# A change to a kernel

A Trainium2 kernel in raw Bass. Each change is traced through the code before it is run; then its result is given, and at the end why.

## The inputs

From the reference program:

~~~python
kernel_name = 'mk_sandwich_d2_jaxref_r8_cc8d99'
~~~

The reference program's inputs, by name, type and shape:

~~~text
L0_attn_hidden_states: float32 [2, 512, 512]
L0_attn_Wq: float32 [4096, 512]
L0_attn_Wk: float32 [1024, 512]
L0_attn_Wv: float32 [1024, 512]
L0_attn_Wo: float32 [512, 4096]
L0_ffn_lora_A: float32 [8, 16, 512]
L0_ffn_lora_B: float32 [8, 512, 16]
L0_ffn_W: float32 [512, 512]
L0_ffn_bias: float32 [512]
L0_ffn_lora_weights: float32 [8]
L1_attn_Wq: float32 [512, 4096]
L1_attn_bq: float32 [4096]
L1_attn_Wk: float32 [512, 4096]
L1_attn_bk: float32 [4096]
L1_attn_Wv: float32 [512, 4096]
L1_attn_bv: float32 [4096]
L1_attn_Wo: float32 [4096, 512]
L1_attn_bo: float32 [512]
L1_attn_gq: float32 [128]
L1_attn_gk: float32 [128]
L1_ffn_w1: float32 [1376, 512]
L1_ffn_w3: float32 [1376, 512]
L1_ffn_w2: float32 [512, 1376]
L1_ffn_lora_A1: float32 [16, 512]
L1_ffn_lora_B1: float32 [1376, 16]
L1_ffn_lora_A3: float32 [16, 512]
L1_ffn_lora_B3: float32 [1376, 16]
L1_ffn_lora_A2: float32 [16, 1376]
L1_ffn_lora_B2: float32 [512, 16]
~~~

## The kernel

This version passes the check below. Parts that the changes do not touch are left out, as marked.

~~~python
from contextlib import ExitStack
import concourse.bass as bass
from concourse import mybir
ALU = mybir.AluOpType
ACT = mybir.ActivationFunctionType
AXX = mybir.AxisListType.X
F32 = mybir.dt.float32
F32R = mybir.dt.float32r
P = 128
B, S, D = 2, 512, 512
T = B * S
TT = T // P
TB = S // P
C = D // P
HD = 128
NH = 32
GH = 4
NG = NH // GH
SLOTS = GH * B
TILES = SLOTS * TB
# ... lines 21 to 28 left out
TURN, EVAC, PV, OUT = 2, 3, 7, 8
TAIL = OUT + TILES
def steps_of(*items):
    by = {}
    for step, item in sorted(items, key=lambda x: x[0]):
        by.setdefault(step, []).append(item)
    return by
def in_order(by):
    return [x for step in sorted(by) for x in by[step]]
FIRST_BANK0 = [("k", 0), ("v", 0), ("vt", 0), ("q", 0)]
# ... lines 39 to 58 left out
QK = ("q", "k")
def any_use(x):
    return True
def of_qk(x):
# ... lines 63 to 65 left out
class Before:
    def __init__(self, first_bank, first_work):
        self.order, self.work_order = first_bank, first_work
    def done(self, x, kind=any_use):
        return sum(map(kind, self.order[:self.order.index(x) + 1]))
    def parity(self, x, kind=any_use):
        return (self.done(x, kind) - kind(x)) % 2
    def work_done(self, x):
        return self.work_order.index(x) + 1
class Body:
    def __init__(self, i, first, last, bank, bank_next, work, work_next, before):
        self.i, self.first, self.last = i, first, last
        self.bank_at = steps_of(*bank, *([] if last else bank_next))
        self.work_at = steps_of(*work, *([] if last else work_next))
        self.order = in_order(self.bank_at)
        self.work_order = in_order(self.work_at)
        self.whole = in_order(steps_of(*bank, *bank_next))
        self.n_work = len(work) + len(work_next)
        self.before = before
        self.next_work = {x for _, x in work_next}
        self.prev = before if first else Body(i - 1, True, False, bank, bank_next, work, work_next, before)
    def start(self, kind=any_use):
        return self.i * sum(map(kind, self.whole)) + sum(map(kind, self.before.order))
    def done(self, x, kind=any_use):
        return self.start(kind) + sum(map(kind, self.order[:self.order.index(x) + 1]))
    def parity(self, x, kind=any_use):
        return sum(map(kind, self.order[:self.order.index(x)])) % 2
# ... lines 93 to 96 left out
    def uses(self, n):
# ... lines 98 to 100 left out
    def lagged(self, n, of=TILES):
        return n < of and (n >= 0 or not self.first)
    def steps(self):
        return range(TAIL if self.last else TILES)
    def slot_at(self, n, lag):
        slot, t = divmod(n - lag, TB)
        return slot if t == 0 and self.lagged(slot, SLOTS) else None
def wait_past(engine, sem, m, per, count):
    if m.first and not (isinstance(count, int) and count > 0):
        return
    engine.wait_ge(sem, m.i * per + count)
class Split:
    def __init__(self, hi, lo):
        self.hi, self.lo = hi, lo
    def __getitem__(self, at):
        return Split(self.hi[at], self.lo[at])
    @property
    def passes(self):
        return self.hi, self.lo
def product(nc, out, left, right, first=True, last=True):
    nc.tensor.matmul(out, left.hi, right.lo, start=first, stop=False, skip_group_check=True)
    nc.tensor.matmul(out, left.lo, right.hi, start=False, stop=False, skip_group_check=True)
    return nc.tensor.matmul(out, left.hi, right.hi, start=False, stop=last, skip_group_check=True)
def rest(engine, out, full, hi):
    return engine.tensor_tensor(out, full, hi.bitcast(F32), ALU.subtract)
class Program:
    def __init__(self, nc, a):
        self.nc, self.a = nc, a
    def sb(self, ctx, name, shape, dt=F32):
        return ctx.enter_context(self.nc.sbuf_tensor(name, shape, dt))
    def split(self, ctx, name, shape):
        return Split(self.sb(ctx, name + "_hi", shape, F32R), self.sb(ctx, name + "_lo", shape, F32R))
# ... lines 133 to 136 left out
    def banks(self, ctx, name, n):
        return [ctx.enter_context(self.nc.psum_tensor(f"{name}{i}", [P, 512], F32)) for i in range(n)]
    def sem(self, ctx, name):
        return ctx.enter_context(self.nc.semaphore(name))
class RowNorms:
    def __init__(self, p, ctx, ctx0, name, rounds, half):
        self.half = half
        self.stats = p.sb(ctx, f"{name}_stats", [P, rounds, TT, 6])
        self.mean_var = p.sb(ctx, f"{name}_mean_var", [P, rounds, TT, 2])
        self.var = p.sb(ctx, f"{name}_var", [P, rounds, TT])
        self.rstd = p.sb(ctx, f"{name}_rstd", [P, rounds, TT])
        self.bias = p.sb(ctx, f"{name}_bias", [P, rounds, TT])
        sems = lambda what: [p.sem(ctx0, f"{name}_{what}{r}") for r in range(rounds)]
        self.measured, self.rooted, self.biased, self.normed = map(sems, "measured rooted biased normed".split())
    def sums(self, dve, r, t, rows):
        dve.bn_stats(self.stats[:, r, t], rows).then_inc(self.measured[r], 1)
    def spread(self, dve, *tiles):
        for r, t in tiles:
            dve.wait_ge(self.measured[r], 3 * t + 1)
            dve.bn_aggr(self.mean_var[:, r, t], self.stats[:, r, t]).then_inc(self.measured[r], 1)
        for r, t in tiles:
            dve.wait_ge(self.measured[r], 3 * t + 2)
            dve.tensor_scalar(self.var[:, r, t:t + 1], self.mean_var[:, r, t, 1:2], LN_EPS, None, ALU.add)\
                .then_inc(self.measured[r], 1)
    def root(self, pool, r, t):
        pool.wait_ge(self.measured[r], 3 * t + 3)
        pool.tensor_tensor(self.rstd[:, r, t:t + 1], self.var[:, r, t:t + 1], self.half[:, 0:1], ALU.pow)\
            .then_inc(self.rooted[r], 1)
    def center(self, dve, r, t):
        dve.wait_ge(self.rooted[r], t + 1)
        dve.scalar_tensor_tensor(self.bias[:, r, t:t + 1], self.mean_var[:, r, t, 0:1], -1.0,
                                 self.rstd[:, r, t:t + 1], ALU.mult, ALU.mult).then_inc(self.biased[r], 1)
    def scaled(self, act, r, t, out, rows):
# ... lines 170 to 175 stand in the diff
    L = f"l{layer}"
    tables = ((BANK0, BANK0_NEXT, WORK0, WORK0_NEXT, Before(FIRST_BANK0, FIRST_WORK0)) if causal
              else (BANK1, BANK1_NEXT, WORK1, WORK1_NEXT, Before(FIRST_BANK1, FIRST_WORK1)))
    before = tables[-1]
    HI = ("vt",) if causal else ("v", "tq", "tk")
    def of_hi(x):
        return x[0] in HI
    width = [(t + 1) * P if causal else S for t in range(TB)]
    with ExitStack() as ctx:
        sb = lambda n, s, dt=F32: p.sb(ctx, f"{L}_{n}", s, dt)
        split = lambda n, s: p.split(ctx, f"{L}_{n}", s)
        sem = lambda n: p.sem(ctx0, f"{L}_{n}")
        score = p.banks(ctx, f"{L}_score", 2)
        turned = p.banks(ctx, f"{L}_turned", 2)
        pv_bank, = p.banks(ctx, f"{L}_pv", 1)
        out_bank, = p.banks(ctx, f"{L}_out", 1)
        general = p.banks(ctx, f"{L}_general", 2)
        NPR = 4
        probs = sb("probs", [P, NPR, S])
        probsT = split("probsT", [P, TB, S])
        qT = split("qT", [P, 2, S])
        kT = split("kT", [P, 2, S])
        oT = split("oT", [P, S])
        w_out = split("w_out", [P, 2, D])
        stage = sb("stage", [P, 2, 512])
        negtop = sb("negtop", [P, TILES])
        total = sb("total", [P, TILES])
        inv = sb("inv", [P, TILES])
        s_score, s_negtop, s_exp, s_inv, s_norm, s_turn, s_turn_hi, s_turn_lo = map(
            sem, "score negtop exp inv norm turn turn_hi turn_lo".split())
        s_pv, s_o_hi, s_o_lo, s_out, s_added = map(sem, "pv o_hi o_lo out added".split())
        s_bank, s_bank_hi, s_free = map(sem, "bank bank_hi bank_free".split())
        s_stage = [sem("stage_even"), sem("stage_odd")]
        s_w_hi, s_w = sem("w_hi"), sem("w")
        s_const, s_zero = sem("const"), sem("zero")
        if causal:
            trig = sb("trig", [P, 4, S])
            mask_raw = sb("mask_raw", [P, P])
            mask = sb("mask", [P, P], F32R)
            ident_r = sb("ident_r", [P, P], F32R)
            s_mask = sem("mask")
            rope = sb("rope", [P, 2, 2, S])
            v_turn = sb("v_turn", [P, S])
            v = split("v", [P, B, TB * HD])
            w_q = split("w_q", [P, 2, C * HD])
            w_k = split("w_k", [P, C * HD])
            w_v = split("w_v", [P, C * HD])
            z = rope[:, 1]
            norms = RowNorms(p, ctx, ctx0, "first_norm", 1, half)
            s_x, s_x_turn, s_x_hi, s_x_lo = [sem("x_in0"), sem("x_in1")], sem("x_turn"), sem("x_hi"), sem("x_lo")
            s_rope_swap, s_rope_sin, s_rope_add, s_rope_hi, s_rope_lo = map(
                sem, "rope_swap rope_sin rope_add rope_hi rope_lo".split())
        else:
            y = sb("y", [P, B, 2, TB, GH * HD])
            v = split("v", [P, TB, GH * HD])
            w_q = split("w_q", [P, C, GH * HD])
            w_k = split("w_k", [P, C, GH * HD])
            w_v = split("w_v", [P, C, GH * HD])
# ... lines 234 to 240 left out
            s_sq, s_var, s_rrms, s_yn, s_gain = map(sem, "sq var rrms yn gain".split())
            s_bq, s_bk, s_bv, s_bo = map(sem, "bq bk bv bo".split())
        def w_dest(x):
            kind, j = x
            if kind == "wo":
                return w_out[:, j % 2]
            w = {"wq": w_q, "wk": w_k, "wv": w_v}[kind]
            if causal:
                return w[:, j % 2] if kind == "wq" else w[:, :]
            return w[:, j]
        def w_source(x, group):
            kind, j = x
            if kind == "wo" or (causal and kind == "wq"):
                return a[f"{L}_{kind}"][group * GH + j % GH]
            return a[f"{L}_{kind}"][group] if causal else a[f"{L}_{kind}"][group * C + j]
# ... lines 256 to 258 left out
        def loop(engine, body):
            body(Body(0, True, False, *tables))
            with engine.Fori(1, NG - 1) as i:
                body(Body(i, False, False, *tables))
            body(Body(NG - 1, False, True, *tables))
        block = ctx.enter_context(nc.Block())
        AHEAD, WEIGHTS_AT = 2, 6
        def columns(t):
            return slice(t * P, (t + 1) * P)
        def x_turned(t):
            return turned[t % 2][:].rearrange("p (c t) -> p c t", c=C)
        @block.sync
        def _(sp):
            if causal:
                for b in range(B):
                    rows = slice(b * TB, (b + 1) * TB)
                    sp.dma_start(acc[:, rows], x_rows[:, rows]).then_inc(s_x[b], 16)
            def load(k, group, x, free):
                if free is not None:
                    sp.wait_ge(s_w, free)
                sp.dma_start(stage[:, k % 2], w_source(x, group)).then_inc(s_stage[k % 2], 16)
            for k, x in enumerate(before.work_order):
                load(k, 0, x, k - 1 if k >= 2 else None)
                if k == 1 and causal:
                    sp.dma_start(trig[:], a["trig"]).then_inc(s_const, 16)
                    sp.dma_start(mask_raw[:], a["mask"]).then_inc(s_const, 16)
                if k == 1 and not causal:
                    sp.dma_start(b_qk[:, 0], a["l1_bq"][0:1].to_broadcast([P, GH * HD])).then_inc(s_bq, 16)
                    sp.dma_start(b_qk[:, 1], a["l1_bk"][0:1].to_broadcast([P, GH * HD])).then_inc(s_bk, 16)
                    sp.dma_start(gains[:, 0:1], a["l1_gq"]).then_inc(s_const, 16)
                    sp.dma_start(gains[:, 1:2], a["l1_gk"]).then_inc(s_const, 16)
                    sp.dma_start(b_v_all[:], a["l1_bv"]).then_inc(s_const, 16)
                    sp.dma_start(acc[:, 0], a["l1_bo"].to_broadcast([P, D])).then_inc(s_bo, 16)
            def body(m):
# ... lines 293 to 306 left out
        def _(pe):
            def bank_use(x, m, part=range(C)):
# ... lines 309 to 311 left out
                bank = general[m.parity(x)]
# ... lines 313 to 325 left out
                elif causal:
                    w = {"q": ("wq", x[1]), "k": ("wk", 0), "v": ("wv", 0)}[kind]
                    if 0 in part:
                        own = m is before or x not in (("q", 1), ("k", 1), ("v", 1))
                        pe.wait_ge(s_w, (m if own else m.prev).work_done(w))
                    batch = x[1] // GH if kind == "q" else x[1]
# ... lines 332 to 345 left out
            def halves(x, n):
                return causal and x[0] != "vt" and n > 0
# ... lines 348 to 458 left out
            def rope_swap(x, m):
                r, count = m.parity(x, of_qk), m.done(x, of_qk)
                act.wait_ge(s_bank, m.done(x))
                if m is not before:
                    act.wait_ge(s_rope_add, count - 2)
                bank, h = general[m.parity(x)], HD // 2
                act.activation(rope[0:h, r, 1], bank[h:HD, :], ACT.Copy)
                act.activation(rope[h:HD, r, 1], bank[0:h, :], ACT.Copy).then_inc(s_rope_swap, 1)
            def rope_hi(x, m):
                act.wait_ge(s_rope_add, m.done(x, of_qk))
                to = qT.hi[:, x[1] % 2] if x[0] == "q" else kT.hi[:, x[1]]
                act.activation(to, rope[:, m.parity(x, of_qk), 0], ACT.Copy).then_inc(s_rope_hi, 1)
# ... lines 471 to 507 left out
            def exponentials(m, n):
                t = n % TB
                act.wait_ge(s_negtop, m.i * TILES + n + 1)
                wait_past(act, s_turn, m, TILES, n - NPR + 1)
                act.activation(probs[:, n % NPR, 0:width[t]], score[n % 2][:, 0:width[t]], ACT.Exp,
                               bias=negtop[:, n:n + 1], accum_out=total[:, n:n + 1]).then_inc(s_exp, 1)
# ... lines 514 to 555 left out
        def _(dve):
            def bank_use(x, m):
# ... lines 558 to 562 left out
                if causal and kind in QK:
# ... lines 564 to 568 left out
                    last = dve.tensor_tensor(rope[:, r, 0], bank[:], trig[:, 2 * (kind == "q")], ALU.mult)
# ... lines 570 to 577 left out
                elif kind == "tk":
                    last = dve.scalar_tensor_tensor(kT.lo[:, x[1] % 2], bank[:], gains[:, 2:3],
                                                    kT.hi[:, x[1] % 2].bitcast(F32), ALU.mult, ALU.subtract)
                else:
# ... lines 582 to 584 left out
                    last = dve.tensor_tensor(y[:, x[1], r, x[2]], bank[:], b_qk[:, r], ALU.add)
# ... lines 586 to 632 left out
            def add_rows(m, j):
                slot, t = divmod(j % TILES, TB)
                row = slot // GH * TB + t
                wait_past(dve, s_out, m, TILES, j + 1)
                dve.tensor_tensor(acc[:, row], out_of(m, j)[:], acc[:, row], ALU.add).then_inc(s_added, 1)
# ... lines 638 to 674 left out
            def work(x, m, k):
                w0 = m.work_start() if m is not before else 0
                pool.wait_ge(s_w_hi, w0 + k + 1)
                rest(pool, w_dest(x).lo, stage[:, k % 2], w_dest(x).hi).then_inc(s_w, 1)
            def rope_add(x, m):
                r, count = m.parity(x, of_qk), m.done(x, of_qk)
                pool.wait_ge(s_rope_swap, count)
                pool.tensor_tensor(rope[:, r, 1], rope[:, r, 1], trig[:, 2 * (x[0] == "q") + 1], ALU.mult)\
                    .then_inc(s_rope_sin, 1)
                pool.wait_ge(s_rope_sin, count)
                pool.wait_ge(s_free, m.done(x))
                pool.tensor_tensor(rope[:, r, 0], rope[:, r, 0], rope[:, r, 1], ALU.add).then_inc(s_rope_add, 1)
            def rope_lo(x, m):
                r = m.parity(x, of_qk)
                pool.wait_ge(s_rope_hi, m.done(x, of_qk))
                hi, lo = (qT.hi[:, x[1] % 2], qT.lo[:, x[1] % 2]) if x[0] == "q" else (kT.hi[:, x[1]], kT.lo[:, x[1]])
                rest(pool, lo, rope[:, r, 0], hi).then_inc(s_rope_lo, 1)
# ... lines 692 to 744 left out
def linear_phase(p, ctx0, xT, acc, ident, half, x_rows, kept):
    nc, a = p.nc, p.a
    NR = 8 * RK
    ATTN, LIN_IN, LIN_OUT, NEXT_IN = range(4)
    AT = {"attn": 0, "add": 1, "lin_in": 2, "turn": 3, "rows": 4, "take": 5, "lin_out": 6, "add_out": 7,
          "next_in": 8, "turn_next": 9}
    WEIGHTS_AT = 2
    with ExitStack() as ctx:
        sb = lambda n, s, dt=F32: p.sb(ctx, f"lin_{n}", s, dt)
        split = lambda n, s: p.split(ctx, f"lin_{n}", s)
        sem = lambda n: p.sem(ctx0, f"lin_{n}")
        x = sb("x", [P, TT, D])
        z, z_next = sb("z", [P, 2, D]), sb("z_next", [P, 2, D])
        w_raw, a_raw, b_raw = sb("w_raw", [P, C, D]), sb("a_raw", [NR, D]), sb("b_raw", [NR, D])
        mix, bias, whole = sb("mix", [NR, 1]), sb("bias", [P, D]), sb("whole", [P, C, D])
        la, lb, w = split("la", [NR, D]), split("lb", [NR, D]), split("w", [P, C, D])
        merge, rows = p.banks(ctx, "lin_merge", 2), p.banks(ctx, "lin_rows", 2)
        turned, turned_next = p.banks(ctx, "lin_turned", 2), p.banks(ctx, "lin_turned_next", 2)
        norms = RowNorms(p, ctx, ctx0, "lin_norm", 4, half)
        s_x = [sem("x_in0"), sem("x_in1")]
        s_a, s_b, s_w, s_bias = sem("a_in"), sem("b_in"), sem("w_in"), sem("bias_in")
        s_scaled, s_hi, s_lo, s_merged, s_whole, s_w_hi, s_w_lo, s_rows, s_taken = map(
            sem, "scaled hi lo merged whole w_hi w_lo rows taken".split())
        s_add, s_add_out, s_turn, s_x_hi, s_x_lo, s_turn_next, s_next_hi, s_next_lo, s_kept = map(
            sem, "add add_out turn x_hi x_lo turn_next next_hi next_lo kept".split())
        block = ctx.enter_context(nc.Block())
# ... lines 771 to 775 left out
        steps = range(TT + AT["turn_next"])
# ... lines 777 to 853 left out
                for t in tiles_at(step, "add"):
# ... lines 855 to 893 left out
                for t in tiles_at(step, "rows"):
# ... lines 895 to 933 left out
def swiglu_phase(p, ctx0, xT, xT_words, acc, ident, half, kept, out_rows):
# ... lines 935 to 937 left out
    AT = {"attn": 0, "add": 1, "ffn_in": 2, "turn": 3}
# ... lines 939 to 942 left out
    with ExitStack() as ctx:
        sb = lambda n, s, dt=F32: p.sb(ctx, f"ffn_{n}", s, dt)
        split = lambda n, s: p.split(ctx, f"ffn_{n}", s)
        sem = lambda n: p.sem(ctx0, f"ffn_{n}")
# ... lines 947 to 958 left out
        rows = p.banks(ctx, "ffn_rows", TB)
        norms = RowNorms(p, ctx, ctx0, "ffn_norm", 3, half)
        s_x = [sem("x_in0"), sem("x_in1")]
        s_side = sem("side_in")
        s_tile = [sem("tile_even"), sem("tile_odd")]
        s_raw = [[sem(f"{w}_{k}") for k in ("even", "odd")] for w in ("w1", "w3", "w2")]
        s_tile_hi, s_tile_lo, s_merged, s_whole, s_w_hi, s_w_lo = map(
            sem, "tile_hi tile_lo merged whole w_hi w_lo".split())
        s_h1, s_h3, s_gate, s_gated, s_g_hi, s_g_lo, s_used, s_rows, s_taken = map(
            sem, "h1 h3 gate gated g_hi g_lo used rows taken".split())
        s_add, s_turn, s_x_hi, s_x_lo, s_kept, s_out_add, s_stored = map(
            sem, "add turn x_hi x_lo kept out_add stored".split())
        s_back = [sem("x_back0"), sem("x_back1")]
        block = ctx.enter_context(nc.Block())
        weights = w1, w3, w2
# ... lines 974 to 1149 left out
        def _(dve):
# ... lines 1151 to 1154 left out
            def whole(o):
                for j in range(3):
                    k = 3 * o + j
                    dve.wait_ge(s_raw[j][o % 2], 16 * (o // 2 + 1))
                    dve.wait_ge(s_merged, k + 1)
                    dve.tensor_tensor(raw(j, o), merge[k % 2][:], raw(j, o), ALU.add).then_inc(s_whole, 1)
            def norm_steps(steps):
                for step in steps:
                    if step == SIDE_AT:
                        dve.wait_ge(s_tile_hi, 1)
                        dve.scalar_tensor_tensor(side[32:64], side_raw[32:64], 2.0, side[32:64].bitcast(F32),
                                                 ALU.mult, ALU.subtract).then_inc(s_tile_lo, 1)
# ... lines 1167 to 1179 left out
                    for t in tiles_at(step, "turn"):
                        dve.wait_ge(s_x_hi, t + 1)
                        rest(dve, xT.lo[:, :, cols(t)], by_chunk(rows[t % TB]), xT.hi[:, :, cols(t)])\
                            .then_inc(s_x_lo, 1)
# ... lines 1184 to 1187 left out
            def add_out(t):
                dve.wait_ge(norms.normed[FFN_OUT], t + 1)
                x_t = x_back[t // TB][t % TB]
                dve.tensor_tensor(x_t, x_t, acc[:, t], ALU.add).then_inc(s_out_add, 1)
            norm_steps(FIRST)
            for b in range(B):
                for o in range(HT):
# ... lines 1195 to 1215 left out
                    dve.tensor_tensor(gated[b], h3[:], gate[b], ALU.mult).then_inc(s_gated, 1)
                    dve.wait_ge(s_g_hi, n + 1)
                    rest(dve, gT.lo[:, n % 2], gated[b], gT.hi[:, n % 2]).then_inc(s_g_lo, 1)
# ... lines 1219 to 1229 left out
        def _(pool):
            def whole_lo(o):
                for j in range(3):
                    pool.wait_ge(s_w_hi, 3 * o + j + 1)
                    rest(pool, weights[j].lo[:, o], raw(j, o), weights[j].hi[:, o]).then_inc(s_w_lo, 1)
            def norm_steps(steps):
                for step in steps:
                    if step == WHOLE_LO_AT:
                        whole_lo(0)
                    for t in tiles_at(step, "add"):
                        pool.wait_ge(s_x[t // TB], 16)
                        pool.wait_ge(norms.normed[ATTN], t + 1)
                        pool.tensor_tensor(x[:, t], x[:, t], acc[:, t], ALU.add).then_inc(s_add, 1)
                    for t in tiles_at(step, "attn"):
                        norms.root(pool, ATTN, t)
                    for t in tiles_at(step, "ffn_in"):
                        norms.root(pool, FFN_IN, t)
            norm_steps(FIRST)
            for o in range(HT):
                if o + 1 < HT:
                    whole_lo(o + 1)
                norm_steps(LATER.get(o, ()))
            for t in range(TT):
                norms.root(pool, FFN_OUT, t)
def build(nc, a, out):
    p = Program(nc, a)
    with ExitStack() as ctx:
        ident = p.sb(ctx, "ident", [P, P])
        half = p.sb(ctx, "half", [P, TB * GH])
        acc = p.sb(ctx, "acc", [P, TT, D])
        xT, xT_words = p.split_and_words(ctx, "xT", [P, C, T])
        made = p.sem(ctx, "made")
        x_rows = a["x"].rearrange("(t p) d -> p t d", p=P)
        out_rows = out.rearrange("(t p) d -> p t d", p=P)
        kept = nc.dram_tensor("x_kept", [T, D], F32, kind="Internal").ap().rearrange("(t p) d -> p t d", p=P)
        with nc.Block() as block:
            @block.gpsimd
            def _(pool):
                pool.memset(ident[:], 0.0).then_inc(made, 1)
                pool.wait_ge(made, 1)
                pool.affine_select(out=ident[:], in_=ident[:], compare_op=ALU.not_equal, fill=1.0, base=0,
# ... lines 1271 to 1277 stand in the diff
def layout(v):
    import numpy as np
    f = {k: np.asarray(x) for k, x in v.items()}
    tall = lambda w, n: w.T.reshape(C, P, n, HD).transpose(2, 1, 0, 3).reshape(n, P, C * HD)
    wide = lambda w: w.reshape(C, P, NG, GH * HD).transpose(2, 0, 1, 3).reshape(NG * C, P, GH * HD)
    inv_freq = (1.0 / np.float32(10000.0) ** (np.arange(0, HD, 2, dtype=np.float32) / np.float32(HD)))
    angle = np.arange(S, dtype=np.float32)[None, :] * inv_freq.astype(np.float32)[:, None]
    c, s = np.cos(angle), np.sin(angle)
    ahead = np.arange(P)[None, :] > np.arange(P)[:, None]
    out = {
        "x": f["L0_attn_hidden_states"].reshape(T, D),
        "l0_wq": tall(f["L0_attn_Wq"], NH), "l0_wk": tall(f["L0_attn_Wk"], NG), "l0_wv": tall(f["L0_attn_Wv"], NG),
        "l0_wo": f["L0_attn_Wo"].T.reshape(NH, HD, D),
        "trig": np.stack([x * k for k in (1.0, SCALE) for x in (np.concatenate([c, c]), np.concatenate([-s, s]))], 1),
        "mask": np.where(ahead, MASKED, 0.0),
        "l0_w": f["L0_ffn_W"].T, "l0_a": f["L0_ffn_lora_A"].reshape(8 * RK, D),
        "l0_b": f["L0_ffn_lora_B"].transpose(0, 2, 1).reshape(8 * RK, D), "l0_bias": f["L0_ffn_bias"].reshape(1, D),
        "l0_mix": f["L0_ffn_lora_weights"].reshape(8, 1),
        "l1_wq": wide(f["L1_attn_Wq"]), "l1_wk": wide(f["L1_attn_Wk"]), "l1_wv": wide(f["L1_attn_Wv"]),
        "l1_wo": f["L1_attn_Wo"].reshape(NH, HD, D),
        "l1_bq": f["L1_attn_bq"].reshape(NG, GH * HD), "l1_bk": f["L1_attn_bk"].reshape(NG, GH * HD),
        "l1_bv": f["L1_attn_bv"].reshape(NH, HD).T, "l1_bo": f["L1_attn_bo"].reshape(1, D),
        "l1_gq": f["L1_attn_gq"].reshape(HD, 1), "l1_gk": f["L1_attn_gk"].reshape(HD, 1),
    }
    def padded(w):
        return np.concatenate([w, np.zeros((w.shape[0], HP - HID), w.dtype)], axis=1)
    def thrice(w):
        three = np.zeros((3, 32, w.shape[1]), w.dtype)
        three[:, :RK] = w
        return three.reshape(96, w.shape[1])
# ... lines 1308 to 1326 left out
~~~

## The check

Each version is built for the chip and then run in the instruction-level simulator with its race detector on. The run must end, and the outputs must be finite and agree with the reference within bounds. A version can fail by a data race, a semaphore race, a deadlock, NaN or inf, wrong values, a read of memory that it has not written, or a refusal by the build. The simulator fills memory that was never written with NaN and refuses most reads of bytes that still belong to an earlier tile. The race detector takes semaphore waits and drains, with what follows from them, as order. Queue order serves between TensorE's matmuls and transposes, except in the row-tile case below; on another engine it does not order a compute instruction's write after an earlier compute instruction's read, whatever the distance. It also counts as data races, when nothing orders them, two engines on one PSUM bank and 32-partition quadrant, reads included; two matmuls from different row tiles of one tiling mode into one bank and quadrant; and two Pool instructions in which different Q7 cores both read or both write the same 16 partitions, the cores being counted from each operand's start partition. A wait on an engine's compute instruction covers its earlier compute instructions. Most reads of SBUF or PSUM bytes last written under another tensor's name are refused, padding included.

## Change 1, to the kernel above

~~~diff
--- before.py
+++ after.py
@@ -170,6 +170,485 @@
         act.wait_ge(self.biased[r], t + 1)
         act.activation(out, rows, ACT.Identity, bias=self.bias[:, r, t:t + 1], scale=self.rstd[:, r, t:t + 1])\
             .then_inc(self.normed[r], 1)
+GROUP_USES = {"q": SLOTS, "pv": SLOTS, "k": B, "v": B, "vt": B}
+class Uses:
+    def __init__(self, at, before):
+        self.at, self.before = at, before
+        self.whole = [x for n, x in sorted((n, x) for n, x in at if n < TILES)]
+        self.late = [x for n, x in at if x[1] < 0]
+class Weights:
+    def __init__(self, at, before):
+        self.at, self.before = at, before
+        self.whole = [x for n, x in sorted(at)]
+class Group:
+    def __init__(self, i, first, last, uses, weights, end):
+        self.i, self.first, self.last = i, first, last
+        self.table, self.weights, self.end = uses, weights, end
+        at = [(n, x) for n, x in uses.at if (x[1] >= 0 or not first) and
+              (n < TILES and x[1] < GROUP_USES[x[0]] if last else n < TILES)]
+        if last:
+            at += [(n + TILES, (x[0], x[1] + GROUP_USES[x[0]])) for n, x in uses.at if x[1] < 0]
+        self.order = [x for n, x in sorted(at)]
+        self.uses_at = steps_of(*at)
+        self.loads_at = steps_of(*[(n, x) for n, x in weights.at if not (last and x[2])])
+        self.loads = in_order(self.loads_at)
+    def start(self, kind=any_use):
+        skipped = 0 if self.first else sum(map(kind, self.table.late))
+        return self.i * sum(map(kind, self.table.whole)) + sum(map(kind, self.table.before)) - skipped
+    def own(self, x):
+        return x in self.order
+    def done(self, x, kind=any_use):
+        if x in self.order:
+            return self.start(kind) + sum(map(kind, self.order[:self.order.index(x) + 1]))
+        if self.first:
+            return sum(map(kind, self.table.before[:self.table.before.index(x) + 1]))
+        whole, earlier = self.table.whole, (x[0], x[1] + GROUP_USES[x[0]])
+        n = whole.index(earlier)
+        assert all(y in whole[:n] for y in self.table.late)
+        return self.start(kind) + sum(map(kind, whole[:n + 1])) - sum(map(kind, whole))
+    def parity(self, x, kind=any_use):
+        fixed = sum(map(kind, self.table.before)) - (0 if self.first else sum(map(kind, self.table.late)))
+        return (fixed + sum(map(kind, self.order[:self.order.index(x)]))) % 2
+    def load_start(self):
+        return self.i * len(self.weights.whole) + len(self.weights.before)
+    def loaded(self, kind, head):
+        if (kind, head, 0) in self.weights.whole:
+            return self.load_start() + self.weights.whole.index((kind, head, 0)) + 1
+        if self.first:
+            return self.weights.before.index((kind, head, 0)) + 1
+        return self.load_start() - len(self.weights.whole) + self.weights.whole.index((kind, head, 1)) + 1
+    def loaded_next(self, kind, head):
+        return self.load_start() + self.weights.whole.index((kind, head, 1)) + 1
+    def lagged(self, n, of=TILES):
+        return n < of and (n >= 0 or not self.first)
+    def steps(self):
+        return range(self.end if self.last else TILES)
+    def slot_at(self, n, lag):
+        slot, t = divmod(n - lag, TB)
+        return slot if t == 0 and self.lagged(slot, SLOTS) else None
+class FirstUses:
+    first = True
+    def __init__(self, order):
+        self.order = order
+    def done(self, x, kind=any_use):
+        return sum(map(kind, self.order[:self.order.index(x) + 1]))
+    def parity(self, x, kind=any_use):
+        return (self.done(x, kind) - kind(x)) % 2
+NORM_LAG, BLOCK_LAG, MOVE_LAG, LAND_LAG, PV_LAG, OUT_LAG = 1, 2, 5, 9, 11, 12
+END0 = TILES + OUT_LAG
+PER_MOVE = TB * TB * 16
+USES0 = ([(4 * s - 4, ("q", s)) for s in range(1, SLOTS + 1)]
+         + [(n, (kind, b)) for b, at in ((1, (6, 9, 14)), (2, (18, 21, 26))) for kind, n in zip(("k", "v", "vt"), at)]
+         + [((4 * s + PV_LAG) % TILES, ("pv", s - SLOTS * (4 * s + PV_LAG >= TILES))) for s in range(SLOTS)])
+LOADS0 = ([(4 * h + 1, ("wo", h, 0)) for h in range(GH)] + [(7, ("wk", 0, 1)), (11, ("wv", 0, 1))]
+          + [(4 * h + 15, ("wq", h, 1)) for h in range(GH)])
+FIRST_LOADS0 = [("wk", 0, 0), ("wv", 0, 0)] + [("wq", h, 0) for h in range(GH)]
+def of_turned(x):
+    return x[0] in ("vt", "pv")
+def grouped_attention(p, ctx0, xT, acc, ident, half, x_rows):
+    nc, a = p.nc, p.a
+    before = FirstUses(FIRST_BANK0)
+    uses, weights = Uses(USES0, FIRST_BANK0), Weights(LOADS0, FIRST_LOADS0)
+    width = [(t + 1) * P for t in range(TB)]
+    with ExitStack() as ctx:
+        sb = lambda n, s, dt=F32: p.sb(ctx, f"l0_{n}", s, dt)
+        split = lambda n, s: p.split(ctx, f"l0_{n}", s)
+        sem = lambda n: p.sem(ctx0, f"l0_{n}")
+        score = p.banks(ctx, "l0_score", 2)
+        out_bank = p.banks(ctx, "l0_out", TB)
+        general = p.banks(ctx, "l0_general", 2)
+        NPR = 4
+        probs = sb("probs", [P, NPR, S])
+        blocks = sb("blocks", [P, 2, TB, TB, P])
+        with ExitStack() as early:
+            moved = p.sb(early, "l0_moved", [P, 2, TB, TB, P])
+        probsT_lo = sb("probsT_lo", [P, 2, TB, TB, P], F32R)
+        probsT_hi = sb("probsT_hi", [P, TB, TB, P], F32R)
+        qT = split("qT", [P, 2, S])
+        kT = split("kT", [P, B, S])
+        oT = split("oT", [P, 2, S])
+        w_out = split("w_out", [P, GH, D])
+        w_q = split("w_q", [P, GH, C * HD])
+        w_k = split("w_k", [P, C * HD])
+        w_v = split("w_v", [P, C * HD])
+        v = split("v", [P, B, TB * HD])
+        v_turn = sb("v_turn", [P, S])
+        w_raw = sb("w_raw", [P, 2, 512])
+        trig = sb("trig", [P, 4, S])
+        mask = sb("mask", [P, S])
+        rope = sb("rope", [P, 2, 2, S])
+        negtop = sb("negtop", [P, TILES])
+        total = sb("total", [P, TILES])
+        inv = sb("inv", [P, TILES])
+        z = rope[:, 1]
+        x_turn = out_bank[0:2]
+        norms = RowNorms(p, ctx, ctx0, "first_norm", 1, half)
+        s_score, s_negtop, s_exp, s_inv, s_norm, s_block = map(sem, "score negtop exp inv norm block".split())
+        s_move = [sem("move_even"), sem("move_odd")]
+        s_land_hi, s_land_lo = sem("land_hi"), sem("land_lo")
+        s_bank, s_bank_hi, s_free, s_out, s_added = map(sem, "bank bank_hi bank_free out added".split())
+        s_raw = [sem("raw_even"), sem("raw_odd")]
+        s_w_hi, s_w = sem("w_hi"), sem("w")
+        s_const, s_zero, s_clear = sem("const"), sem("zero"), sem("clear")
+        s_x, s_x_turn, s_x_hi, s_x_lo = [sem("x_in0"), sem("x_in1")], sem("x_turn"), sem("x_hi"), sem("x_lo")
+        s_rope_swap, s_rope_sin, s_rope_add, s_rope_hi, s_rope_lo = map(
+            sem, "rope_swap rope_sin rope_add rope_hi rope_lo".split())
+        W = {"wq": w_q, "wo": w_out}
+        def w_dest(x):
+            kind, h, _ = x
+            return W[kind][:, h] if kind in W else {"wk": w_k, "wv": w_v}[kind][:, :]
+        def w_source(x, group):
+            kind, h, _ = x
+            return a[f"l0_{kind}"][group * GH + h] if kind in W else a[f"l0_{kind}"][group]
+        def loop(engine, body):
+            body(Group(0, True, False, uses, weights, END0))
+            with engine.Fori(1, NG - 1) as i:
+                body(Group(i, False, False, uses, weights, END0))
+            body(Group(NG - 1, False, True, uses, weights, END0))
+        def columns(t):
+            return slice(t * P, (t + 1) * P)
+        def x_turned(t):
+            return x_turn[t % 2][:].rearrange("p (c t) -> p c t", c=C)
+        def by_quarter(rows):
+            return rows.rearrange("p (g x) -> p g x", g=TB)
+        def by_token(bank):
+            return bank[:].rearrange("p (g t i) -> p t g i", g=TB, t=TB)
+        def tokens(rows):
+            return rows.rearrange("p (t g i) -> p t g i", g=TB, t=TB)
+        def landing_chunks(n, m):
+            for lag, chunks in ((LAND_LAG, (0, 1)), (LAND_LAG + 1, (2, 3))):
+                slot = m.slot_at(n, lag)
+                if slot is not None:
+                    for k in chunks:
+                        yield slot, k
+        AHEAD, WEIGHTS_AT = 2, 6
+        block = ctx.enter_context(nc.Block())
+        @block.sync
+        def _(sp):
+            for b in range(B):
+                rows = slice(b * TB, (b + 1) * TB)
+                sp.dma_start(acc[:, rows], x_rows[:, rows]).then_inc(s_x[b], 16)
+            def load(k, group, x, free):
+                if free is not None:
+                    sp.wait_ge(s_w, free)
+                sp.dma_start(w_raw[:, k % 2], w_source(x, group)).then_inc(s_raw[k % 2], 16)
+            for k, x in enumerate(weights.before):
+                load(k, 0, x, k - 1 if k >= 2 else None)
+                if k == 1:
+                    sp.dma_start(trig[:], a["trig"]).then_inc(s_const, 16)
+                    sp.dma_start(mask[:, S - P:S], a["mask"]).then_inc(s_const, 16)
+            def move(m, slot):
+                wait_past(sp, s_block, m, TILES, TB * (slot + 1))
+                if not (m.first and slot < 2):
+                    sp.wait_ge(s_bank, m.done(("pv", slot - 2)))
+                else:
+                    sp.wait_ge(s_clear, 1)
+                for g in range(TB):
+                    for c in range(TB):
+                        sp.dma_start(moved[32 * c:32 * c + 32, slot % 2, :, g],
+                                     blocks[32 * g:32 * g + 32, slot % 2, :, c]).then_inc(s_move[slot % 2], 16)
+            def body(m):
+                for n in m.steps():
+                    for x in m.loads_at.get(n, []):
+                        k = m.loads.index(x)
+                        load(k, m.i + x[2], x, m.load_start() + k - 1)
+                    slot = m.slot_at(n, MOVE_LAG)
+                    if slot is not None:
+                        move(m, slot)
+            loop(sp, body)
+        @block.tensor
+        def _(pe):
+            def bank_use(x, m, part=range(C)):
+                kind, j = x
+                if 0 in part and (m is not before or m.done(x) > 2):
+                    pe.wait_ge(s_free, m.done(x) - 2)
+                bank = general[m.parity(x)]
+                if kind == "pv":
+                    wait_past(pe, s_land_lo, m, TILES, TB * (j + 1))
+                    b, h = divmod(j % SLOTS, GH)
+                    if h == 0:
+                        pe.wait_ge(s_free, m.done(("vt", b)))
+                    for k in range(TB):
+                        seen = slice(k * 32, P)
+                        right = Split(probsT_hi[:, k, :, seen], probsT_lo[:, j % 2, k, :, seen])
+                        last = product(nc, by_quarter(bank[:])[:, :, seen], v[:, b, k * HD:(k + 1) * HD], right,
+                                       k == 0, k == TB - 1)
+                elif kind == "vt":
+                    pe.wait_ge(s_free, m.done(("v", j)))
+                    for t in range(TB):
+                        last = pe.transpose(bank[:, t * P:(t + 1) * P], v_turn[:, t * P:(t + 1) * P], ident[:])
+                else:
+                    batch, h = divmod(j % SLOTS, GH) if kind == "q" else (j % B, 0)
+                    ahead = m is not before and j >= GROUP_USES[kind]
+                    if 0 in part:
+                        if m is before:
+                            pe.wait_ge(s_w, weights.before.index((f"w{kind}", h, 0)) + 1)
+                        else:
+                            pe.wait_ge(s_w, (m.loaded_next if ahead else m.loaded)(f"w{kind}", h))
+                    left = w_dest((f"w{kind}", h, 0))
+                    for c in part:
+                        last = product(nc, bank[:], left[:, c * HD:(c + 1) * HD],
+                                       xT[:, c, batch * S:(batch + 1) * S], c == 0, c == C - 1)
+                if C - 1 in part:
+                    last.then_inc(s_bank, 1)
+            def halves(x, n):
+                return x[0] in ("q", "k", "v") and n > 0
+            for t in range(TT):
+                pe.wait_ge(norms.normed[0], t + 1)
+                if t >= 2:
+                    pe.wait_ge(s_x_lo, t - 1)
+                for c in range(C):
+                    last = pe.transpose(x_turn[t % 2][:, c * P:(c + 1) * P], z[:, t % 2, c * P:(c + 1) * P], ident[:])
+                last.then_inc(s_x_turn, 1)
+            pe.wait_ge(s_x_lo, TT)
+            for x in before.order:
+                bank_use(x, before)
+            def project(m, slot, t):
+                b, h = divmod(slot, GH)
+                if t == 0:
+                    pe.wait_ge(s_free, m.done(("pv", slot)))
+                    if b >= 0:
+                        pe.wait_ge(s_w, m.loaded("wo", h))
+                if h == 0:
+                    wait_past(pe, s_added, m, B * TB, TB * (b - 1) + t + 1)
+                last = product(nc, out_bank[t][:], oT[:, slot % 2, t * P:(t + 1) * P], w_out[:, h], h == 0, h == GH - 1)
+                last.then_inc(s_out, 1)
+            def body(m):
+                for n in m.steps():
+                    if n < TILES:
+                        slot, t = divmod(n, TB)
+                        if t == 0:
+                            pe.wait_ge(s_rope_lo, m.done(("q", slot), of_qk))
+                        wait_past(pe, s_exp, m, TILES, n - 1)
+                        last = product(nc, score[n % 2][:, 0:width[t]], qT[:, slot % 2, t * P:(t + 1) * P],
+                                       kT[:, slot // GH, 0:width[t]])
+                        last.then_inc(s_score, 1)
+                    if m.lagged(n - OUT_LAG):
+                        project(m, *divmod(n - OUT_LAG, TB))
+                    for x in m.uses_at.get(n, []):
+                        bank_use(x, m, range(C // 2, C) if halves(x, n) else range(C))
+                    for x in m.uses_at.get(n + 1, []):
+                        if n + 1 < TILES and halves(x, n + 1):
+                            bank_use(x, m, range(C // 2))
+            loop(pe, body)
+        @block.scalar
+        def _(act):
+            def work(x, m, k):
+                if m is before:
+                    start = 0
+                else:
+                    start = m.load_start()
+                    kind, h, _ = x
+                    if kind == "wo":
+                        wait_past(act, s_out, m, TILES, TB * (h + GH + 1 - SLOTS))
+                    else:
+                        act.wait_ge(s_bank, m.done(("q", GH + h) if kind == "wq" else (kind[1], 1)))
+                act.wait_ge(s_raw[k % 2], 8 * (start + k - k % 2) + 16)
+                act.activation(w_dest(x).hi, w_raw[:, k % 2], ACT.Copy).then_inc(s_w_hi, 1)
+            def bank_hi(x, m):
+                kind, j = x
+                bank = general[m.parity(x)]
+                act.wait_ge(s_bank, m.done(x))
+                if kind == "vt":
+                    act.activation(v.hi[:, j % B], bank[:], ACT.Copy).then_inc(s_bank_hi, 1)
+                else:
+                    wait_past(act, s_out, m, TILES, TB * (j - 1))
+                    act.activation(tokens(oT.hi[:, j % 2]), by_token(bank), ACT.Copy).then_inc(s_bank_hi, 1)
+            def rope_swap(x, m):
+                r, count = m.parity(x, of_qk), m.done(x, of_qk)
+                act.wait_ge(s_bank, m.done(x))
+                if m is not before:
+                    act.wait_ge(s_rope_add, count - 2)
+                bank, h = general[m.parity(x)], HD // 2
+                act.activation(rope[0:h, r, 1], bank[h:HD, :], ACT.Copy)
+                act.activation(rope[h:HD, r, 1], bank[0:h, :], ACT.Copy).then_inc(s_rope_swap, 1)
+            def rope_hi(x, m):
+                act.wait_ge(s_rope_add, m.done(x, of_qk))
+                to = qT.hi[:, x[1] % 2] if x[0] == "q" else kT.hi[:, x[1] % B]
+                act.activation(to, rope[:, m.parity(x, of_qk), 0], ACT.Copy).then_inc(s_rope_hi, 1)
+            for t in range(TT + 1):
+                if t == WEIGHTS_AT:
+                    for k in range(AHEAD):
+                        work(weights.before[k], before, k)
+                if t < TT:
+                    if t >= 2:
+                        act.wait_ge(s_x_turn, t - 1)
+                    norms.scaled(act, 0, t, z[:, t % 2], acc[:, t])
+                if t >= 1:
+                    act.wait_ge(s_x_turn, t)
+                    act.activation(xT.hi[:, :, columns(t - 1)], x_turned(t - 1), ACT.Copy).then_inc(s_x_hi, 1)
+            for k in range(AHEAD, len(weights.before)):
+                work(weights.before[k], before, k)
+            for x in before.order:
+                if x[0] == "vt":
+                    bank_hi(x, before)
+                elif x[0] in QK:
+                    rope_swap(x, before)
+                    rope_hi(x, before)
+            def exponentials(m, n):
+                t = n % TB
+                act.wait_ge(s_negtop, m.i * TILES + n + 1)
+                wait_past(act, s_block, m, TILES, n - NPR + 1)
+                act.activation(probs[:, n % NPR, 0:width[t]], score[n % 2][:, 0:width[t]], ACT.Exp,
+                               bias=negtop[:, n:n + 1], scale=-1.0, accum_out=total[:, n:n + 1]).then_inc(s_exp, 1)
+            def landed_hi(m, slot, k):
+                if k == 0:
+                    wait_past(act, s_move[slot % 2], m, SLOTS // 2 * PER_MOVE, (slot // 2 + 1) * PER_MOVE)
+                seen = slice(k * 32, P)
+                act.activation(probsT_hi[:, k, :, seen], moved[:, slot % 2, k, :, seen], ACT.Copy)\
+                    .then_inc(s_land_hi, 1)
+            def body(m):
+                for n in m.steps():
+                    if n < TILES:
+                        exponentials(m, n)
+                    for slot, k in landing_chunks(n, m):
+                        landed_hi(m, slot, k)
+                    for x in m.uses_at.get(n - 1, []):
+                        if x[0] in QK:
+                            rope_hi(x, m)
+                    if n == 0 and not m.first:
+                        pass
+                    for x in m.loads_at.get(n, []):
+                        work(x, m, m.loads.index(x))
+                    for x in m.uses_at.get(n, []):
+                        if of_turned(x):
+                            bank_hi(x, m)
+                        elif x[0] in QK:
+                            rope_swap(x, m)
+            loop(act, body)
+        @block.vector
+        def _(dve):
+            def bank_use(x, m):
+                kind, j = x
+                bank = general[m.parity(x)]
+                if of_turned(x):
+                    dve.wait_ge(s_bank_hi, m.done(x, of_turned))
+                else:
+                    dve.wait_ge(s_bank, m.done(x))
+                if kind in QK:
+                    r = m.parity(x, of_qk)
+                    count = m.done(x, of_qk)
+                    if m is not before:
+                        dve.wait_ge(s_rope_lo, count - 2)
+                    dve.wait_ge(s_rope_swap, count)
+                    last = dve.tensor_tensor(rope[:, r, 0], bank[:], trig[:, 2 * (kind == "q")], ALU.mult)
+                elif kind == "v":
+                    last = dve.tensor_copy(v_turn[:], bank[:])
+                elif kind == "vt":
+                    last = rest(dve, v.lo[:, j % B], bank[:], v.hi[:, j % B])
+                else:
+                    last = rest(dve, tokens(oT.lo[:, j % 2]), by_token(bank), tokens(oT.hi[:, j % 2]))
+                last.then_inc(s_free, 1)
+            for t in range(TT + 2):
+                if t < TT:
+                    dve.wait_ge(s_x[t // TB], 16)
+                    norms.sums(dve, 0, t, acc[:, t])
+                    norms.spread(dve, (0, t))
+                    norms.center(dve, 0, t)
+                if t >= 2:
+                    dve.wait_ge(s_x_hi, t - 1)
+                    rest(dve, xT.lo[:, :, columns(t - 2)], x_turned(t - 2), xT.hi[:, :, columns(t - 2)])\
+                        .then_inc(s_x_lo, 1)
+            dve.wait_ge(s_const, 32)
+            for x in before.order:
+                bank_use(x, before)
+            dve.memset(mask[:, 0:S - P], 0.0).then_inc(s_zero, 1)
+            for t in range(TT):
+                last = dve.memset(acc[:, t], 0.0)
+            last.then_inc(s_zero, 1)
+            dve.wait_ge(s_zero, 2)
+            def tops(m, n):
+                w = width[n % TB]
+                dve.wait_ge(s_score, m.i * TILES + n + 1)
+                dve.tensor_tensor_reduce(out=score[n % 2][:, 0:w], in0=score[n % 2][:, 0:w], in1=mask[:, S - w:S],
+                                         scale=-1.0, scalar=3.0e38, op0=ALU.add, op1=ALU.min,
+                                         accum_out=negtop[:, n:n + 1]).then_inc(s_negtop, 1)
+            def turn_blocks(m, n):
+                slot, t = divmod(n, TB)
+                wait_past(dve, s_norm, m, TILES, n + 1)
+                if t == 0:
+                    wait_past(dve, s_move[slot % 2], m, SLOTS // 2 * PER_MOVE, slot // 2 * PER_MOVE)
+                if m.first and n == 0:
+                    dve.wait_ge(s_clear, 1)
+                w = width[t]
+                to = blocks[:, slot % 2].rearrange("p k c x -> p (k c) x")[:, 0:w // 32, 32 * t:32 * t + 32]
+                dve.transpose(to, probs[:, n % NPR, 0:w]).then_inc(s_block, 1)
+            def landed_lo(m, slot, k):
+                wait_past(dve, s_land_hi, m, TILES, TB * slot + k + 1)
+                seen = slice(k * 32, P)
+                rest(dve, probsT_lo[:, slot % 2, k, :, seen], moved[:, slot % 2, k, :, seen], probsT_hi[:, k, :, seen])\
+                    .then_inc(s_land_lo, 1)
+            def add_rows(m, b, t):
+                wait_past(dve, s_out, m, TILES, TB * (b * GH + GH - 1) + t + 1)
+                row = b % B * TB + t
+                dve.tensor_tensor(acc[:, row], out_bank[t][:], acc[:, row], ALU.add).then_inc(s_added, 1)
+            def body(m):
+                for n in m.steps():
+                    if m.lagged(n - NORM_LAG):
+                        j = (n - NORM_LAG) % TILES
+                        wait_past(dve, s_exp, m, TILES, n - NORM_LAG + 1)
+                        dve.reciprocal(inv[:, j:j + 1], total[:, j:j + 1]).then_inc(s_inv, 1)
+                    if n < TILES:
+                        tops(m, n)
+                    for slot, k in landing_chunks(n, m):
+                        landed_lo(m, slot, k)
+                    if m.lagged(n - BLOCK_LAG):
+                        turn_blocks(m, n - BLOCK_LAG)
+                    slot, t = divmod(n - OUT_LAG, TB)
+                    if m.lagged(n - OUT_LAG) and slot % GH == GH - 1:
+                        add_rows(m, slot // GH, t)
+                    for x in m.uses_at.get(n, []):
+                        bank_use(x, m)
+            loop(dve, body)
+        @block.gpsimd
+        def _(pool):
+            def work(x, m, k):
+                w0 = m.load_start() if m is not before else 0
+                pool.wait_ge(s_w_hi, w0 + k + 1)
+                rest(pool, w_dest(x).lo, w_raw[:, k % 2], w_dest(x).hi).then_inc(s_w, 1)
+            def rope_add(x, m):
+                r, count = m.parity(x, of_qk), m.done(x, of_qk)
+                pool.wait_ge(s_rope_swap, count)
+                pool.tensor_tensor(rope[:, r, 1], rope[:, r, 1], trig[:, 2 * (x[0] == "q") + 1], ALU.mult)\
+                    .then_inc(s_rope_sin, 1)
+                pool.wait_ge(s_rope_sin, count)
+                pool.wait_ge(s_free, m.done(x))
+                pool.tensor_tensor(rope[:, r, 0], rope[:, r, 0], rope[:, r, 1], ALU.add).then_inc(s_rope_add, 1)
+            def rope_lo(x, m):
+                r = m.parity(x, of_qk)
+                pool.wait_ge(s_rope_hi, m.done(x, of_qk))
+                hi, lo = (s.__getitem__((slice(None), x[1] % 2)) for s in
+                          ((qT.hi, qT.lo) if x[0] == "q" else (kT.hi, kT.lo)))
+                rest(pool, lo, rope[:, r, 0], hi).then_inc(s_rope_lo, 1)
+            pool.memset(blocks[:], 0.0).then_inc(s_clear, 1)
+            for t in range(TT):
+                if t == WEIGHTS_AT:
+                    for k in range(AHEAD):
+                        work(weights.before[k], before, k)
+                norms.root(pool, 0, t)
+            for k in range(AHEAD, len(weights.before)):
+                work(weights.before[k], before, k)
+            for x in before.order:
+                if x[0] in QK:
+                    rope_add(x, before)
+                    rope_lo(x, before)
+            def body(m):
+                for n in m.steps():
+                    if m.lagged(n - NORM_LAG):
+                        j = (n - NORM_LAG) % TILES
+                        tile = probs[:, j % NPR, 0:width[j % TB]]
+                        wait_past(pool, s_inv, m, TILES, n - NORM_LAG + 1)
+                        pool.nop(nofuse=True)
+                        pool.tensor_scalar(tile, tile, inv[:, j:j + 1], 1.0, ALU.mult, ALU.mult).then_inc(s_norm, 1)
+                    for x in m.uses_at.get(n - 2, []):
+                        if x[0] in QK:
+                            rope_lo(x, m)
+                    for x in m.loads_at.get(n, []):
+                        work(x, m, m.loads.index(x))
+                    for x in m.uses_at.get(n, []):
+                        if x[0] in QK:
+                            rope_add(x, m)
+            loop(pool, body)
 def attention_phase(p, ctx0, layer, xT, acc, ident, half, x_rows=None):
     nc, a = p.nc, p.a
     causal = layer == 0
@@ -1271,7 +1750,7 @@
                                    pattern=[[-1, P]], channel_multiplier=1).then_inc(made, 1)
                 pool.memset(half[:], -0.5).then_inc(made, 1)
                 pool.wait_ge(made, 3)
-        attention_phase(p, ctx, 0, xT, acc, ident, half, x_rows)
+        grouped_attention(p, ctx, xT, acc, ident, half, x_rows)
         linear_phase(p, ctx, xT, acc, ident, half, x_rows, kept)
         attention_phase(p, ctx, 1, xT, acc, ident, half)
         swiglu_phase(p, ctx, xT, xT_words, acc, ident, half, kept, out_rows)
~~~

### Trace

1. Hunks, in order.
- Hunk 1 adds `Uses`, `Weights`, `Group`, `FirstUses` and their tables (`USES0`, `LOADS0`).
- It also adds `grouped_attention`. New SBUF buffers: `blocks`, `moved`, `probsT_hi`, `probsT_lo`, `mask` [P, S], `trig`, `w_raw`, whole-group `w_q` and `w_out`. PSUM: 2 `score`, 4 `out_bank`, 2 `general`. Semaphores: `s_block`, `s_move[2]`, `s_land_hi/lo`, `s_clear`, `s_const` and others.
- Hunk 2 makes `build` call `grouped_attention` for layer 0. The old causal route, with its `mask_raw`, `mask` F32R, `ident_r` and `s_mask`, no longer runs.

2. Space. PSUM is 2+4+2 = 8 banks, all of them. SBUF per partition in KiB: probs 8, blocks 16, moved/probsT_lo 16 shared, probsT_hi 8, qT, kT, oT and v 8 each, w_out 16, w_q 16, w_k 4, w_v 4, v_turn 2, w_raw 4, trig 8, mask 2, rope 8: 144. The outer acc is 16 and xT 32, so roughly 193 with small tensors. The Trainium skill gives about 208 usable, so this fits.

3. Do `moved` and `probsT_lo` share bytes? `early` closes before `probsT_lo` is allocated, and both are 16 KiB, so probably yes. For slot s, chunk k, `landed_lo` reads `moved[:, s%2, k, :, seen]`, last written by the DMA under that name, and writes the same positions as `probsT_lo`. The PE reads exactly that `seen` range under `probsT_lo`. ACT's earlier read of `moved` is ordered by `s_land_hi`. The next DMA into the slot waits `s_bank` for `("pv", slot - 2)`. Each read meets its own name.

4. Do the transpose indices fit? `blocks[32g+i, k, c, 32t+j]` holds query 128t+32g+j, key 128k+32c+i. The move swaps g and c, giving partition 32c+i = key inside chunk k and free (g, 32t+j). `seen = slice(k * 32, P)` means t >= k, the causal part. `by_token` reorders (g t i) to (t g i). The values agree, and `pool.memset(blocks[:], 0.0)` fills the blocks that causal widths never write.

5. Move counts. Each slot issues 16 DMAs of 16, so 256; four slots per parity give 1024 = `SLOTS // 2 * PER_MOVE`. Slot 0 waits for 256, slot 2 for 512. In group 1, slot -2 waits for 1024 + (-1+1)*256 = 1024. The last, in group 7, waits for 7*1024 + 1024 at slot 6. All are complete totals with no later same-parity move issued yet, because that move needs the PV to finish.

6. Is single-buffered `probsT_hi` overwritten early? Slot 1 lands at n = 13; `("pv", 0)` is at n = 11, where ACT's `bank_hi` waits `s_bank` for it. ACT therefore has seen the PE finish, and the PE had waited `s_land_lo`. At the wrap, slot -1 lands at n = 5 after `("pv", -2)` at n = 3. It closes.

7. `probs` reuse: `exponentials` at n waits `s_block` >= n-3, so tile n-4 has been transposed. DVE transposes it at its step n-2, before needing exp n, so there is no cycle. The Pool normalisation waits `s_inv`, which follows `s_exp`.

8. `kT` and `v` reuse: `("k", 1)` at step 6 rewrites batch 1, whose last scores were at step 31 of the previous group; ACT's own later `exponentials` cover the PE reads. `("vt", 2)` at 26 follows `("pv", 3)` at 23, and ACT has waited for that bank. These close.

9. Mask: `out` becomes -(score + mask), the minimum gives -max, and `scale=-1.0` in the exponential restores the sign. `mask[:, S - w:S]` puts the triangle on the last 128 columns. DVE waits `s_const` 32 and `s_zero` 2 before `tops`, so its reads are ordered.

10. Who else reads DMA-loaded constants? The SP issues `sp.dma_start(trig[:], a["trig"]).then_inc(s_const, 16)`. The Pool reads `trig` in `rope_add`: `rope[:, r, 1], trig[:, 2 * (x[0] == "q") + 1], ALU.mult`. The only printed wait on `s_const` in the new function is `dve.wait_ge(s_const, 32)`. Does it reach the Pool's first read?

11. First use is `("k", 0)`. The Pool waits `s_rope_swap` >= 1. ACT's `rope_swap` waits `s_bank` >= 1, and with `m is before` nothing more. The PE's projection waits `s_w` >= 1 and `s_x_lo` >= 8; with `m.done(x)` = 1 it skips `s_free`. DVE's eighth `s_x_lo` increment stands before its `s_const` wait. So the chain carries nothing from `s_const`.

12. Could another wait cover it? The Pool's `pool.wait_ge(s_free, m.done(x))` follows DVE's constant wait, but it stands after the sine multiply. Pool `work` waits `s_w_hi`, which follows `s_raw` for weight loads. Loads k = 2 to 5 are issued on the SP after `trig`, so their completion might seem to imply it. The Trainium skill's DMA page says completion is not FIFO per issuing engine, and that only a DMA's own full semaphore count shows its data landed. `s_raw` counts other DMAs. The `trig` write and the Pool read therefore have no order.

13. What went away with the old route? The old causal path had `mask_raw` and an F32R `mask` with `s_mask`, so some engine converted the loaded mask and must have waited on `s_const`. Those lines and the old Pool preamble are left out, so which engine carried that order is not visible. In the new function ACT and Pool certainly have no such wait.

14. Remaining places. `acc` is zeroed by DVE after `s_x_hi` 8, which follows every ACT read of it. `x_turn` uses `out_bank[0:2]`, released by `s_x_lo` 8 before the first `project` at n = 12. `w_out` reloads wait `s_out` for the previous projection. No fault appears there.

15. Weighing. The new relayout, the aliasing and the counts hold. The one fault found is the Pool's first read of `trig` sine rows, unordered with their DMA on every schedule. In time the data would very likely have landed, so values would look right, but the race detector judges by order. The doubt is whether the later weight loads on the same queue are taken as order. The forecast is a data race on `trig`.

Verdict before the run: it fails with a data race (chance of passing: 35 in 100).

### Result

The version deadlocked.

~~~text
DeadlockException: Deadlock detected!
simulate(): machine quiescent with 42 timeline(s) still parked — deadlock:
  core 0 I-2373: parked on SemWait { wait: SyncWait { sync_type: semaphore, id: 123, ant_name: Some("l0_w"), wait_mode: sem_ge_imm, wait_value: Some(82), wait_reg: None }, receive_overhead_ns: 29 }
  core 0 I-2392: parked on DeviceAcqu
~~~

## Trying a fix

The message shows a wait for 82 on `l0_w`, the semaphore `s_w`, and is cut in the next entry. `LOADS0` has 10 loads and `FIRST_LOADS0` 6, so group 7 starts at 7 * 10 + 6 = 76. `Group` drops the loads with `x[2]` set from the last group, which leaves the four `wo` loads: `s_w` ends at 80. The added `loaded` still ranks a load in `self.weights.whole`, where ("wo", 3, 0) has index 5 behind `wk` and `wv`. `pe.wait_ge(s_w, m.loaded("wo", h))` in `project` therefore asks for 76 + 5 + 1 = 82, which never comes. Head 2 asks for 80 where 79 is its count. A repair must rank the load among those the group issues, `self.loads`. Mending `loaded` serves every caller; `loaded_next` is not reached in the last group.

~~~diff
--- before.py
+++ after.py
@@ -213,6 +213,6 @@
         return self.i * len(self.weights.whole) + len(self.weights.before)
     def loaded(self, kind, head):
-        if (kind, head, 0) in self.weights.whole:
-            return self.load_start() + self.weights.whole.index((kind, head, 0)) + 1
+        if (kind, head, 0) in self.loads:
+            return self.load_start() + self.loads.index((kind, head, 0)) + 1
         if self.first:
             return self.weights.before.index((kind, head, 0)) + 1
~~~

In group 7 the four `wo` waits become 77, 78, 79 and 80, all of which the Pool reaches. In the other groups `loads` equals `whole`, so no count changes, and the `wq`, `wk` and `wv` branches stay. The tail's `pv` uses and the `s_out` and `s_added` totals also close. The doubt is what the stop hid: the values, and the Pool's read of `trig` without its own wait on `s_const`, though no race on it was shown before the deadlock. Chance of passing: 82 in 100.

The patched version passed the check.

The run confirms that ranking in `self.loads` ends the deadlock, and that nothing it hid fails the check; the patched version was not run on a chip. The patch cures the fault: in the last group the wait for head 3 drops from 82 to 80 and the wait for head 2 from 80 to 79, and the waits for heads 0 and 1 stay at 77 and 78. Only the 82 was out of reach; the 80 for head 2 was one load more than it needs, and would have come. It adds no wait and gives up no overlap or part of the change. `loaded_next` still ranks in `whole`, which is harmless while the last group never calls it.

## Why change 1 failed

The deciding rule comes from the code: a wait must not ask for more than the increments issued. `loaded` ranked head 3's load in a list that also holds loads which the last group never issues. Before the change layer 0 ran through `attention_phase` with `Body`, and neither `Group` nor its `loaded` existed.

A chip would hang too (not run): the debugging page of the Trainium skill names an unsatisfiable semaphore wait as a cause of hangs.

The trace in hindsight. No step evaluated `Group.loaded`. Step 14 checked that "`w_out` reloads wait `s_out`" and closed with "No fault appears there", without testing the count that the PE waits for. Setting the index in `whole` beside the filter `not (last and x[2])` for group 7 would have shown the fault.

Step 12's conclusion was false. The Pool's `work` for the first weights waits, through ACT's full `s_raw` counts, for loads issued on the SP after `trig`. Both transfers have 128 partitions outermost, so each uses 16 engines. The DMA page of the Trainium skill says a semaphore increment lands only after every earlier write from that SDMA engine; its non-FIFO warning concerns a later DMA on fewer engines. So the `trig` read is ordered. The patched version leaves those lines as they were and passed, which agrees. Steps 10, 11 and 15 built the forecast on that reading; step 11's own chain lacks `s_const`, but omits the Pool's earlier `work` calls. Step 15's claim that the counts hold was also false, for the last group's `s_w` waits.

To carry over. When a last loop body drops entries from a schedule table, evaluate every wait count for that body against the increments it actually issues, and check which list the index is taken from.
